# A change to a kernel

A Trainium2 kernel in raw Bass. Each change is traced through the code before it is run; then its result is given, and at the end why.

## The inputs

From the reference program:

~~~python
kernel_name = 'mk_xattn_seq_d2_seqx_r4_999e5a'
~~~

The reference program's inputs, by name, type and shape:

~~~text
x: float32 [1, 2048, 256]
ctx_768: float32 [1, 1601, 192]
L0_xattn_W_proj: float32 [192, 256]
L0_xattn_b_proj: float32 [256]
L0_xattn_g_state: float32 [256]
L0_xattn_beta_state: float32 [256]
L0_xattn_g_input: float32 [256]
L0_xattn_beta_input: float32 [256]
L0_xattn_g_out: float32 [256]
L0_xattn_beta_out: float32 [256]
L0_xattn_W_u: float32 [512, 256]
L0_xattn_b_u: float32 [256]
L0_xattn_W_r: float32 [512, 256]
L0_xattn_b_r: float32 [256]
L0_xattn_W_n: float32 [512, 256]
L0_xattn_b_n: float32 [256]
L1_xattn_ln1_g: float32 [256]
L1_xattn_ln1_b: float32 [256]
L1_xattn_ln2_g: float32 [256]
L1_xattn_ln2_b: float32 [256]
L1_xattn_ln3_g: float32 [256]
L1_xattn_ln3_b: float32 [256]
L1_xattn_sa_wq: float32 [256, 256]
L1_xattn_sa_bq: float32 [256]
L1_xattn_sa_wk: float32 [256, 256]
L1_xattn_sa_bk: float32 [256]
L1_xattn_sa_wv: float32 [256, 256]
L1_xattn_sa_bv: float32 [256]
L1_xattn_sa_wo: float32 [256, 256]
L1_xattn_sa_bo: float32 [256]
L1_xattn_ca_wq: float32 [256, 256]
L1_xattn_ca_bq: float32 [256]
L1_xattn_ca_wk: float32 [256, 192]
L1_xattn_ca_bk: float32 [256]
L1_xattn_ca_wv: float32 [256, 192]
L1_xattn_ca_bv: float32 [256]
L1_xattn_ca_wo: float32 [256, 256]
L1_xattn_ca_bo: float32 [256]
L1_xattn_mlp_w1: float32 [1024, 256]
L1_xattn_mlp_b1: float32 [1024]
L1_xattn_mlp_w2: float32 [256, 1024]
L1_xattn_mlp_b2: float32 [256]
~~~

## The kernel

This version passes the check below. Parts that the changes do not touch are left out, as marked.

~~~python
from contextlib import ExitStack
import numpy as np
import concourse.bass as bass
from concourse import mybir
F32 = mybir.dt.float32
F32R = mybir.dt.float32r
I32 = mybir.dt.int32
ALU = mybir.AluOpType
ACT = mybir.ActivationFunctionType
AX = mybir.AxisListType.X
P = 128
T = 2048
L = 1601
D = 256
CTX = 192
TILES = T // P
CHUNK = 512
CHUNKS = T // CHUNK
TPC = CHUNK // P
LT = -(-L // P)
LLAST = L - (LT - 1) * P
HEADS, HD = 16, 16
# ... lines 23 to 25 left out
HID = 4 * D
# ... lines 27 to 29 left out
NPART = 2
# ... lines 31 to 33 left out
HALF = 64
LPAD = L + 3
CW = CTX + 1
SUM = CTX - P
LAG = 2
RING = 4
# ... lines 40 to 52 left out
ROWS0 = ["L0_xattn_b_u", "L0_xattn_b_n", "L0_xattn_g_out", "L0_xattn_beta_out"]
# ... lines 54 to 72 left out
class Map:
# ... lines 74 to 80 left out
    def put(self, name, shape, dt, off):
        return self.nc.alloc_sbuf_tensor_at(name, shape, dt, offset=off)
    def new(self, name, shape, dt):
        return self.put(name, shape, dt, self.region(int(np.prod(shape[1:])) * 4))
# ... lines 85 to 91 left out
def wait(eng, s, value):
    if not isinstance(value, int) or value > 0:
        eng.wait_ge(s, value)
# ... lines 95 to 100 left out
def build(nc, ctx, d, out):
    def sem(name):
        return ctx.enter_context(nc.semaphore(name))
    m = Map(nc, -(-nc.sbuf_base // 32) * 32, nc.sbuf_usable_end)
# ... lines 105 to 110 stand in the diff
    small = m.new("small", [P, 288], F32)
    flag = m.new("flag", [1, 3], I32)
# ... lines 113 to 121 left out
    oW1 = m.region(2 * HID * 4)
# ... lines 123 to 139 left out
    SQ = s.new("SQ", [P, 2, CHUNK], F32)
    PARTS = s.new("PARTS", [P, 2, NPART, CHUNK], F32)
    R = s.new("R", [HEADS, CHUNK], F32)
    CAWQ = s.new("CAWQ", [P, 2, D], F32)
# ... lines 144 to 149 stand in the diff
    ctxT = s.new("ctxT", [P, 2, LPAD], F32)
    WQ = s.new("WQ", [P, 2, D], F32)
    s = Map(nc, oKST + 2 * T * 4, oV)
    CHI = s.new("CHI", [P, 2, LPAD], F32)
    CLO = s.new("CLO", [P, 2, LPAD], F32)
    CN = s.new("CN", [P, LT, 2 * CW], F32)
    WN = s.new("WN", [P, 2, D + 1], F32)
    QP = [m.put("QP0", [P, 4, CHUNK], F32, oP + 4 * CHUNK * 4), m.put("QP1", [P, 4, CHUNK], F32, oKST)]
    OC = m.put("OC", [P, 2, CHUNK], F32, oKST + 4 * CHUNK * 4)
    assert 6 * CHUNK <= 2 * LPAD
    PH = m.put("PH", [P, RING, CHUNK], F32, oV + T * 8)
    PL = m.put("PL", [P, RING, CHUNK], F32, oV + T * 8 + RING * CHUNK * 4)
    PEXP = m.put("PEXP", [P, RING, CHUNK], F32, oV + T * 8 + RING * CHUNK * 4)
    CAKV = m.put("CAKV", [P, 2, 2, D], F32, oP)
    CABV = m.put("CABV", [P, D], F32, oP + 4 * D * 4)
# ... lines 165 to 171 left out
    CN32 = m.put("CN32", [P, LT, CW], F32, oON)
# ... lines 173 to 180 left out
    PS = ctx.enter_context(nc.psum_tensor("PS", [P, 8, CHUNK], F32))
# ... lines 182 to 187 left out
    def col(name, c=0):
        i = 2 * COLS.index(name) + c
        return cols[:, i:i + 1]
# ... lines 191 to 194 left out
    BRH, NEGM, RS0, STAT, AG, NVAR, NA, NB, NY, NI = 0, 2, 8, 10, 40, 50, 54, 58, 62, 66
    KM, KMT, NCF, QM, QMT, TB, FM, MX = 70, 80, 82, 84, 92, 94, 97, 128
    AGX, NYX, MXP, NMX = 192, 224, 256, 272
    def sm(o, n=1, p=P):
        return small[0:p, o:o + n]
# ... lines 200 to 209 left out
    S = {n: sem(n) for n in names}
    CTX_PARTS = ((0, 2 * CHUNK), (2 * CHUNK, L - 2 * CHUNK))
    s_ctx = [sem(f"ctx_loaded{i}") for i in range(len(CTX_PARTS))]
# ... lines 213 to 222 left out
    NKS = (TILES, LT)
    KEYS = (T, L)
# ... lines 225 to 243 stand in the diff
        ks, qs = ([(kind, n * CHUNK, CHUNK, mm) for mm in range(2)] for kind in "kq")
        norms = [("norm", CHUNKS + 2 * n + i, CHUNK, 0) for i in range(2)]
        stage3.append([(10 * n + i,) + e for i, e in
# ... lines 247 to 261 left out
    def tile_at(k, behind):
        return k - behind if 0 <= k - behind < TILES else None
# ... lines 264 to 270 stand in the diff
        j = k % TPC
        if j == 0 or k // TPC + 1 >= CHUNKS:
# ... lines 273 to 283 stand in the diff
            return KPARTS[:, mm], S[f"k_parts_stored{mm}"], (i - CHUNKS) // 2
        n = i if i < CHUNKS else CHUNKS + (i - CHUNKS) // 2 if i < 3 * CHUNKS else i - CHUNKS
        return PARTS[:, mm], S[f"parts_stored{mm}"], n
    def wait_parts_stored(eng, n, kind=""):
        for mm in range(2):
            eng.wait_ge(S[f"{kind}parts_stored{mm}"], 16 * n)
    def events(a, first):
        NK = NKS[a]
# ... lines 292 to 314 left out
    @block.sync
    def _(sp):
# ... lines 317 to 335 stand in the diff
        sp.dma_start(headsum[:], d["headsum"]).then_inc(S["const_loaded"], 16)
        sp.dma_start(ident[:], d["ident"]).then_inc(S["const_loaded"], 16)
        sp.dma_start(spread[:], d["spread"]).then_inc(S["const_loaded"], 16)
        for i in range(len(ROWS0)):
            sp.dma_start(rows0[:, i, :], d["rows0"][i, :].partition_broadcast(P)).then_inc(S["const_loaded"], 16)
        sp.dma_start(WN[:, 0, :], d["Wr1"][0:P, :]).then_inc(S["w0_loaded"], 16)
        sp.dma_start(WN[0:SUM + 1, 1, :], d["Wr1"][P:CW, :]).then_inc(S["w0_loaded"], 16)
        sp.dma_start(X[:], d["x"].rearrange("(n p) d -> p n d", p=P)).then_inc(S["x_loaded"], 16)
        sp.dma_start(od, d["ones"]).then_inc(S["rows1_loaded"], 16)
        for i in range(len(ROWS1)):
            sp.dma_start(rows1[:, i, :], d["rows1"][i, :].partition_broadcast(P)).then_inc(S["rows1_loaded"], 16)
        for i, n in enumerate(("saq", "sak", "sav")):
            sp.dma_start(SAW[:, i], d[n].rearrange("(c p) n -> p c n", p=P)).then_inc(S["saw_loaded"], 16)
# ... lines 349 to 355 stand in the diff
            for odd in range(2):
                sp.dma_start(stack[odd * HALF + SROW:odd * HALF + NROW, pairs.start * T:pairs.stop * T],
                             od[:, pairs.start * T:pairs.stop * T]).then_inc(s_to, 16)
        def load_keys(g, cols_, s_to):
            for b, part in enumerate(KBLOCK):
                rows = kd[0][part, g * GH * HD:(g + 1) * GH * HD, cols_] \
                    .rearrange("(j two d) n -> two d j n", two=2, d=HD)
                for odd in range(2):
                    at_ = odd * HALF + b * HD
                    sp.dma_start(KST[0][at_:at_ + HD, 2 * g:2 * g + 2, cols_], rows[odd]).then_inc(s_to, 16)
# ... lines 366 to 480 left out
    def _(gp):
        gp.memset(ctxT[:, :, L:LPAD], 0.0).then_inc(S["pads_cleared"], 1)
# ... lines 483 to 489 stand in the diff
            buffer, stored, _ = part_buffer(u if place is None else place)
            gp.wait_ge(S["parts_ready"], u + 1)
            gp.sem_inc(S["pool_stepped"], 1)
            gp.dma_start(dst[:, mm * P:(mm + 1) * P, bass.ds(n, w)].rearrange("r p n -> p r n"),
                         buffer[:, :, 0:w]).then_inc(stored, 16)
        def store_shift(i, a, n):
            gp.wait_ge(S["shift_ready"], i + 1)
            gp.sem_inc(S["pool_stepped"], 1)
            gp.dma_start(sd[a][:, :, bass.ds(n, CHUNK)].rearrange("r h n -> h r n"), Rp[:]) \
                .then_inc(S["shift_stored"], 16)
        gp.wait_ge(S["ctx_taken_dve"], LT)
        gp.dma_start(vd, V[:, 0:LT].rearrange("p k h e -> p (k h e)")).then_inc(S["v_cross_stored"], 16)
# ... lines 502 to 504 left out
        gp.wait_ge(S["w0_loaded"], 80)
        gp.tensor_scalar(W0[:, 2, 0:2, :], W0[:, 2, 0:2, :], 0.5, None, ALU.mult).then_inc(S["w0_halved"], 1)
        for i in range(CHUNKS):
            if i == 1:
                gp.wait_ge(S["l0_pv"], STEPS)
                gp.memset(V[:, TILES // 2:TILES], 1.0).then_inc(S["v_cleared"], 1)
# ... lines 511 to 519 left out
        with gp.Fori(0, CHUNKS - 1) as c:
            for tt in range(TPC):
                gp.wait_ge(A[1]["out_ready"], c * TPC + tt + 1)
                gp.sem_inc(S["pool_stepped"], 1)
                gp.dma_start(out[bass.ds((c * TPC + tt) * P, P), :], XH[:, tt, :]) \
                    .then_inc(S["out_stored"], 16)
# ... lines 526 to 535 stand in the diff
            wait(act, stored, 16 * before)
# ... lines 537 to 543 stand in the diff
            q = QP[b % 2]
            if mm == 0:
                act.activation(q[:, 0, :].bitcast(F32R), PS[:, bank, :], ACT.Identity).then_inc(S["l0_q_hi"], 1)
            else:
                act.activation(q[0:HALF, 3, :].bitcast(F32R), PS[0:HALF, bank, :], ACT.Identity)
                act.activation(q[:, 2, :].bitcast(F32R), PS[:, bank, :], ACT.Identity).then_inc(S["l0_q_hi"], 1)
        def shift_row(b):
# ... lines 551 to 558 stand in the diff
            for c in range(2):
                ins = act.activation(CHI[:, c, n:n + w].bitcast(F32R), ctxT[:, c, n:n + w], ACT.Identity)
            ins.then_inc(S["ctx_hi"], 1)
# ... lines 562 to 578 stand in the diff
            act.wait_ge(S["ln1_T"], i + 1)
            for c in range(2):
# ... lines 581 to 589 left out
        def exps(n):
            kr = key_rows(1, n % LT)
            act.wait_ge(S["l0_scores"], n + 1)
            if n == 0:
                act.wait_ge(S["v_cross_stored"], 16)
            wait(act, S["l0_pv"], n + 1 - RING)
            act.activation(PH[0:kr, n % RING, :].bitcast(F32R), PS[0:kr, n % 2, :], ACT.Exp, scale=SCALE0)
            act.activation(PEXP[0:kr, n % RING, :], PS[0:kr, n % 2, :], ACT.Exp, scale=SCALE0) \
                .then_inc(S["l0_exp"], 1)
# ... lines 599 to 612 left out
        def state_hat(i):
            if i is None:
                return
            if i == 0:
                act.wait_ge(S["x_normed"], 1)
            act.activation(XHS[:, i % 2, 0, :], X[:, i, :], ACT.Identity, scale=sm(NYX + i), bias=sm(NMX + i))
# ... lines 619 to 628 left out
        def slot(k):
# ... lines 630 to 632 left out
            if b >= CHUNKS:
# ... lines 634 to 644 left out
                    candidate(g)
                qkv(LATE.get(k, ()))
# ... lines 647 to 667 stand in the diff
                    state_hat(tile_at(k, 3))
# ... lines 669 to 677 stand in the diff
                    candidate(g)
            if h is not None:
# ... lines 680 to 684 left out
        for a in range(2):
# ... lines 686 to 690 left out
            def chunk(c, first):
                for t in range(steps):
                    kr = key_rows(a, t % NK)
# ... lines 694 to 708 left out
            if a == 1:
# ... lines 710 to 720 left out
                for n in range(2 * units):
# ... lines 722 to 725 left out
                    act.activation(HIDT[:, i, half * END:(half + 1) * END],
                                   PS[:, END_HIDDEN[n % len(END_HIDDEN)], 0:END], ACT.Gelu,
                                   bias=col("L1_xattn_mlp_b1", i)).then_inc(at["unit_taken"], 1)
    @block.tensor
    def _(pe):
# ... lines 731 to 738 stand in the diff
        def take(bank, *released):
            if bank in held:
                pe.wait_ge(*held[bank])
            held[bank] = released
        def q_unit(b, mm):
            if mm == 0:
                pe.wait_ge(S["xt_loaded"], 16 * (b + 2))
            take(q_bank(b, mm), S["l0_q_lo"], 2 * b + mm + 1)
            for c in range(2):
                ins = pe.matmul(PS[:, q_bank(b, mm), :], WQ[:, c, mm * P:(mm + 1) * P], XT[:, c, :],
# ... lines 749 to 760 stand in the diff
            pe.matmul(PS[:, bank, 0:w], q[:, 0, tt * P:(tt + 1) * P].bitcast(F32R),
                      CHI[:, 0, n:n + w].bitcast(F32R), start=True, stop=False)
            pe.matmul(PS[:, bank, 0:w], q[:, 2, tt * P:(tt + 1) * P].bitcast(F32R),
                      CHI[:, 1, n:n + w].bitcast(F32R), start=False, stop=True).then_inc(S["l0_max"], 1)
        def max_rows(b):
            pe.wait_ge(S["l0_negmax"], b + 1)
            take(rows_bank(b), S["l0_shift"], b + 1)
            for tt in range(TPC):
# ... lines 769 to 802 stand in the diff
            for c in range(2):
                ins = pe.transpose(PS[:, 2, c * P:(c + 1) * P], XH1[:, i % 2, c * P:(c + 1) * P], ident[:])
            ins.then_inc(S["ln1_T"], 1)
        def qkv(entries):
            for u, kind, n, w, mm in entries:
                bank = qkv_bank(u)
# ... lines 809 to 822 left out
        def l0_scores(n):
            b, kt = divmod(n, LT)
            kr, q = key_rows(1, kt), QP[b % 2]
            keys = slice(kt * P, kt * P + kr)
            if n == 0:
                pe.wait_ge(S["ctx_lo"], 1)
# ... lines 829 to 832 left out
            out_ = PS[0:kr, n % 2, :]
            pe.matmul(out_, CHI[:, 0, keys].bitcast(F32R), q[:, 0, :].bitcast(F32R), start=True, stop=False)
            pe.matmul(out_, CHI[:, 0, keys].bitcast(F32R), q[:, 1, :].bitcast(F32R), start=False, stop=False)
            pe.matmul(out_, CLO[:, 0, keys].bitcast(F32R), q[:, 0, :].bitcast(F32R), start=False, stop=False)
# ... lines 837 to 846 stand in the diff
                for bank in (4, 5):
                    take(bank, S["l0_oc"], b + 1)
            hi, lo = PH[0:kr, n % RING, :].bitcast(F32R), PL[0:kr, n % RING, :].bitcast(F32R)
# ... lines 850 to 855 left out
        def route(i):
# ... lines 857 to 862 stand in the diff
            pe.matmul(PS[:, 6, 0:D + 1], OC[0:SUM + 1, 1, tt * P:(tt + 1) * P], WN[0:SUM + 1, 1, :],
# ... lines 864 to 871 left out
        def gates(i):
            pe.wait_ge(S["l0_concat"], i + 1)
            wait(pe, S["l0_candz"], i)
# ... lines 875 to 973 left out
        for a in range(2):
# ... lines 975 to 984 left out
            def general(f):
# ... lines 986 to 988 left out
                def one(c):
                    for g in range(GROUPS):
                        pe.wait_ge(G[f]["q"], 16 * QLOADS * (c * GROUPS + g + 1))
                        for j in range(GH):
                            for tt in range(TPC):
                                if g or j or tt:
                                    pe.wait_ge(G[f]["max"], (c * GROUPS + g) * GH * TPC + j * TPC + tt)
                                lo, pair = (j % 2) * HALF, 2 * g + j // 2
# ... lines 997 to 1026 left out
            def scores(c, n, first):
                h = c * steps * 2 + n
                t, half = n // 2, n % 2
                g, kt = t // NK, t % NK
                kr = key_rows(a, kt)
# ... lines 1032 to 1044 left out
                for jj in range(2):
                    lo = jj * HALF
# ... lines 1047 to 1050 left out
            def pv(c, t):
                g, kt = t // NK, t % NK
                kr = key_rows(a, kt)
# ... lines 1054 to 1077 left out
            def piece(kind, i, q, part, at=at):
                first, last = part == 0, part == PARTS_OF[kind] - 1
                def share(n):
                    w = n // PARTS_OF[kind]
                    return range(part * w, (part + 1) * w)
                if kind == "y":
                    if i == 0 and first:
                        pe.wait_ge(at["normed"], (q + 1) * GP)
                        pe.wait_ge(at["wop"], 16)
                    for g in share(GP):
                        ins = pe.matmul(PS[:, 7, 0:D], ONF[:, g, i * P:(i + 1) * P], WOP[:, g, :],
                                        start=(g == 0), stop=(g == GP - 1))
                    if last:
                        ins.then_inc(at["y"], 1)
                if kind == "h":
                    pe.wait_ge(at["hat"], q + 1)
                    for tt in range(TPC):
                        ins = pe.transpose(PS[:, 7, tt * P:(tt + 1) * P],
                                           XH[:, tt, i * P:(i + 1) * P], ident[:])
                    ins.then_inc(at["hT"], 1)
                if kind in ("u", "m"):
                    if first:
                        pe.wait_ge(at["hc"], 2 * q + 2)
                    for c in share(2):
                        ins = pe.matmul(PS[:, 7, :], (CAWQ if kind == "u" else W1)[:, c, i * P:(i + 1) * P],
                                        HC[:, c, :], start=(c == 0), stop=(c == 1))
                    if last:
                        ins.then_inc(at["unit"], 1)
                if kind == "n":
                    norm(3 * CHUNKS + q, CHUNK, 7, share(2))
                if kind == "o":
                    if first:
                        pe.wait_ge(at["gelu"], q + 1)
                    for k in share(HID // P):
                        ins = pe.matmul(PS[:, 7, 0:D], HIDT[:, k, i * P:(i + 1) * P], W2[:, k, :],
                                        start=(k == 0), stop=(k == HID // P - 1))
                    if last:
                        ins.then_inc(at["mlp"], 1)
# ... lines 1116 to 1199 left out
    def _(ve):
# ... lines 1201 to 1219 left out
        def two(dst, src, link):
            link(ve.tensor_copy(dst[0].bitcast(F32R), src))
            return ve.tensor_tensor(dst[1].bitcast(F32R), src, dst[0], ALU.subtract)
# ... lines 1223 to 1229 stand in the diff
            ve.wait_ge(S["parts_ready"], u + 1)
        def lower_parts(u, w, mm):
            ve.wait_ge(S["squares"], u + 1)
            hi, lo = (part_buffer(u)[0][:, r, 0:w] for r in range(NPART))
            ve.tensor_tensor(lo.bitcast(F32R), lo, hi, ALU.subtract).then_inc(S["parts_ready"], 1)
            ve.wait_ge(S["parts_ready"], u + 1)
        def k_norm(i, a, n, w, bank=6):
            ve.wait_ge(S["norms"], i + 1)
            ve.tensor_reduce(sm(KM + 4 * a + n, 1, HEADS), PS[0:HEADS, bank, 0:w], AX, ALU.max) \
                .then_inc(S["norms_taken"], 1)
            ve.wait_ge(S["norms_taken"], i + 1)
            if n == CHUNKS - 1:
                ch(ve.tensor_reduce(sm(KMT + a, 1, HEADS), sm(KM + 4 * a, 4, HEADS), AX, ALU.max))
                ch(ve.tensor_scalar(sm(NCF + a, 1, HEADS), sm(KMT + a, 1, HEADS), -1.0 / (2 * AMGM), None,
                                    ALU.mult))
# ... lines 1245 to 1248 left out
        def q_norm(i, n, bank):
# ... lines 1250 to 1252 left out
            ve.tensor_reduce(small[0:HEADS, bass.ds(QM + n, 1)], PS[0:HEADS, bank, :], AX, ALU.max) \
                .then_inc(S["norms_taken"], 1)
            ve.wait_ge(S["norms_taken"], i + 1)
            shift_rows(CHUNKS + n)
        def v_features(n, kr):
            return V[0:kr, n, :, :].rearrange("p (b r) (q e) -> p b (r q) e", r=2, e=HD)[:, :, 0:4:3, :]
        def q_lo(b, mm):
            ve.wait_ge(S["l0_q_hi"], 2 * b + mm + 1)
            bank, q = q_bank(b, mm), QP[b % 2]
            if mm == 0:
                ins = ve.tensor_tensor(q[:, 1, :].bitcast(F32R), PS[:, bank, :], q[:, 0, :], ALU.subtract)
            else:
                ins = ve.tensor_tensor(q[HALF:P, 2, :].bitcast(F32R), PS[HALF:P, bank, :], q[HALF:P, 2, :],
# ... lines 1266 to 1311 stand in the diff
            for i in tiles:
                ins = ve.bn_stats(sm(96 + 6 * i, 6), X[:, i, :])
            ch(ins)
            if tiles.stop < TILES:
                return
            for i in range(TILES):
                ins = ve.bn_aggr(sm(AGX + 2 * i, 2), sm(96 + 6 * i, 6))
            ch(ins)
            rsqrt(TILES, ch, ag=AGX, y=sm(NYX, TILES), tmp=(128, 144, 160, 176))
            mean = sm(AGX, 2 * TILES).rearrange("p (n two) -> p n two", two=2)[:, :, 0:1].rearrange("p n o -> p (n o)")
            ve.scalar_tensor_tensor(out=sm(NMX, TILES), in0=mean, scalar=-1.0, in1=sm(NYX, TILES),
                                    op0=ALU.mult, op1=ALU.mult).then_inc(S["x_normed"], 1)
# ... lines 1324 to 1327 left out
        def qkv(entries):
            for u, kind, n, w, mm in entries:
# ... lines 1330 to 1334 left out
                elif kind == "norm":
# ... lines 1336 to 1338 left out
                    ve.tensor_reduce(sm(QM + c, 1, HEADS), PS[0:HEADS, qkv_bank(u), :], AX, ALU.max) \
                        .then_inc(S["norms_taken"], 1)
                    ve.wait_ge(S["norms_taken"], n + 1)
                elif kind == "v":
# ... lines 1343 to 1346 left out
                    if n == TILES // 2:
                        ve.wait_ge(S["v_cleared"], 2)
                    ve.tensor_tensor(v_features(n, P),
                                     PS[:, qkv_bank(u), 0:D].rearrange("p (b r e) -> p b r e", r=2, e=HD),
                                     row("L1_xattn_sa_bv").rearrange("p (b r e) -> p b r e", r=2, e=HD),
                                     ALU.add).then_inc(S["v_unit_taken"], 1)
# ... lines 1353 to 1358 stand in the diff
                             ALU.subtract).then_inc(S["l0_lo"], 1)
        def norms(r, f, h):
# ... lines 1361 to 1409 left out
        def slot(k):
# ... lines 1411 to 1421 left out
            if j == 0:
                more = b + 1 < CHUNKS
                lower(n)
                if more:
                    q_lo(b + 1, 0)
                lower(n + 1)
                gates(g)
                if more:
                    q_lo(b + 1, 1)
                lower(n + 2)
                norms(r, f, h)
                finish(f)
                candidate(g)
                lower(n + 3)
                if k == 0:
                    x_stats(range(0, 6))
                return
            ms = max_share(k)
            def maxima(i):
# ... lines 1441 to 1443 left out
                    negmax(b + 1)
            lower(n)
            maxima(0)
            norms(r, f, h)
            maxima(1)
            maxima(2)
            lower(n + 1)
            gates(g)
            maxima(3)
            if j == TPC - 1:
                maxima(4)
            finish(f)
            lower(n + 2)
            if j < TPC - 1:
# ... lines 1458 to 1465 stand in the diff
                qkv(stage3[DENSE[k]])
        for a in range(2):
            NK, at = NKS[a], A[a]
            def decide(f):
                _, c0, n = DECIDES[f]
                _, column_ready, made = decision(f)
                ve.wait_ge(S["norms_taken"], (3 + a) * CHUNKS if f != 1 else 4 * CHUNKS - 1)
# ... lines 1473 to 1548 left out
            def piece(kind, i, q, a=a, at=at):
                if kind in "yo":
                    xt = X[:, bass.ds(q * TPC + i, 1), :].rearrange("p o d -> p (o d)")
                if kind == "y":
                    ve.wait_ge(at["y"], q * TPC + i + 1)
                    ve.tensor_tensor(XH[:, i, :], PS[:, 7, 0:D], row(("L1_xattn_sa_bo", "L1_xattn_ca_bo")[a]),
                                     ALU.add).then_inc(at["y_taken"], 1)
                    ve.wait_ge(at["y_taken"], q * TPC + i + 1)
                    ch(ve.tensor_tensor(xt, XH[:, i, :], xt, ALU.add))
                    stats(xt, i, ch)
                if kind == "h":
                    ln = ("L1_xattn_ln2_", "L1_xattn_ln3_")[a]
                    ve.wait_ge(at["hT"], 2 * q + i + 1)
                    ve.tensor_scalar(HC[:, i, :], PS[:, 7, :], col(ln + "g", i), col(ln + "b", i),
                                     ALU.mult, ALU.add).then_inc(at["hc"], 1)
                    ve.wait_ge(at["hc"], 2 * q + i + 1)
                if kind == "u":
                    ve.wait_ge(at["unit"], 2 * q + i + 1)
                    wait(ve, S[f"parts_stored{i}"], 16 * (CQ // 2 + q - CHUNKS))
                    ve.tensor_scalar(PARTS[:, i, 1, :], PS[:, 7, :], col("L1_xattn_ca_bq", i), None, ALU.add) \
                        .then_inc(at["unit_taken"], 1)
                    ve.wait_ge(at["unit_taken"], 2 * q + i + 1)
                    parts(CQ // 2 + q, CHUNK, i)
                if kind == "n":
                    q_norm(3 * CHUNKS + q, q, 7)
                if kind == "m":
                    ve.wait_ge(at["unit"], HID // P * q + i + 1)
                    ve.tensor_scalar(HIDT[:, i, :], PS[:, 7, :], col("L1_xattn_mlp_b1", i), None, ALU.add) \
                        .then_inc(at["unit_taken"], 1)
                    ve.wait_ge(at["unit_taken"], HID // P * q + i + 1)
                if kind == "o":
                    ve.wait_ge(at["mlp"], q * TPC + i + 1)
                    ve.tensor_tensor(XH[:, i, :], PS[:, 7, 0:D], row("L1_xattn_mlp_b2"), ALU.add) \
                        .then_inc(at["mlp_taken"], 1)
                    ve.wait_ge(at["mlp_taken"], q * TPC + i + 1)
                    ve.tensor_tensor(XH[:, i, :], XH[:, i, :], xt, ALU.add).then_inc(at["out_ready"], 1)
                    ve.wait_ge(at["out_ready"], q * TPC + i + 1)
# ... lines 1586 to 1656 left out
def kernel(**inputs):
# ... lines 1658 to 1681 left out
    headsum = _np.zeros((P, 2, HEADS), _np.float32)
    spread = _np.zeros((P, P), _np.float32)
    for p in range(P):
        for half in range(2):
# ... lines 1686 to 1688 left out
    data.update(headsum=headsum, spread=spread, ident=_np.eye(P, dtype=_np.float32), ones=ones)
# ... lines 1690 to 1699 left out
~~~

## The check

Each version is built for the chip and then run in the instruction-level simulator with its race detector on. The run must end, and the outputs must be finite and agree with the reference within bounds. A version can fail by a data race, a semaphore race, a deadlock, NaN or inf, wrong values, a read of memory that it has not written, or a refusal by the build. The simulator fills memory that was never written with NaN and refuses most reads of bytes that still belong to an earlier tile.

## Change 1, to the kernel above

~~~diff
--- before.py
+++ after.py
@@ -105,6 +105,7 @@
     ident = m.new("ident", [P, P], F32)
     spread = m.new("spread", [P, P], F32)
     headsum = m.new("headsum", [P, 2, HEADS], F32)
+    headR = m.new("headR", [P, 2, HEADS], F32)
     cols = m.new("cols", [P, NCOL + 2], F32)
     rows1 = m.new("rows1", [P, len(ROWS1), D], F32)
     X = m.new("X", [P, TILES, D], F32)
@@ -144,6 +145,7 @@
     NQ = m.put("NQ", [P, CHUNK], F32, oQST + 7 * CHUNK * 4)
     KPARTS = m.put("KPARTS", [P, 2, NPART, CHUNK], F32, oW1)
     ONES = m.put("ONES", [P, LPAD], F32, oW1)
+    KA = m.put("KA", [P, 3, D], F32, oW1)
     hF = m.put("hF", [P, 2, 2 * CHUNK], F32, oP)
     SAW = m.put("SAW", [P, 3, 2, D], F32, oXH)
     s = Map(nc, oKST, oV)
@@ -225,19 +227,19 @@
     def key_rows(a, kt):
         return min(P, KEYS[a] - kt * P)
     CK, SQK, CQ = 0, 2 * CHUNKS, 6 * CHUNKS
-    def numbered(entries):
-        out, u = [], 0
-        for e in entries:
-            out.append((None if e[0] in ("norm", "max") else u,) + e)
-            u += e[0] not in ("norm", "max")
-        return out
     pcs = pieces(L)
-    stage1 = [("v", kt, 0, 0) for kt in range(LT)]
-    for i, (n, w) in enumerate(pcs):
-        stage1 += [("k", n, w, mm) for mm in range(2)]
-        stage1 += [("max", i * len(pcs) + p, 0, 0) for p in range(len(pcs))]
-        stage1 += [("norm", i, w, 0)]
-    stage1 = numbered(stage1)
+    MAXES = TPC * len(pcs)
+    FIRST_MAX = [(tt, p) for half in range(2) for tt in range(TPC) for p in (2 * half, 2 * half + 1)]
+    START = [("v", n) for n in range(6)]
+    for n in range(6, LT):
+        START += [("max", 2 * (n - 6)), ("max", 2 * (n - 6) + 1), ("v", n)]
+    START += [("max", n) for n in range(2 * (LT - 6), MAXES)]
+    CONTEXT_KEYS = {1: [("k", 0)], 2: [("k", 1)], 4: [("norm", 0), ("k", 2)], 5: [("k", 3)],
+                    7: [("norm", 1), ("k", 4)], 8: [("k", 5)], 10: [("norm", 2), ("k", 6)], 11: [("k", 7)],
+                    12: [("norm", 3)]}
+    CONTEXT_ORDER = [e for n in sorted(CONTEXT_KEYS) for e in CONTEXT_KEYS[n]]
+    def context_bank(e):
+        return 6 + CONTEXT_ORDER.index(e) % 2
     stage3, taken3, done3 = [], [], []
     for n in range(CHUNKS):
         vs = [("v", kt, 0, 0) for kt in range(n * TPC, (n + 1) * TPC)]
@@ -264,7 +266,9 @@
     def q_bank(b, mm):
         return 2 + mm if b else 4 + mm
     def max_bank(m):
-        return 2 + m % 2 if m >= TPC * len(pcs) else (4, 5, 7)[m % 3]
+        return 2 + m % 2 if m >= MAXES else (4, 5, 7)[m % 3]
+    def max_tile(m):
+        return FIRST_MAX[m] if m < MAXES else divmod(m % MAXES, len(pcs))
     def rows_bank(b):
         return 2 if b else 4
     def max_share(k):
@@ -273,11 +277,6 @@
             return []
         first = (k // TPC + 1) * TPC * len(pcs)
         return [first + m for m in ((0, 1, 2, 3, 4, 5), (6, 7, 8, 9, 10, 11), (12, 13, 14, 15))[j - 1]]
-    def taken(u):
-        kinds = [e[1] for e in stage1 if e[0] is not None]
-        if kinds[u] == "k":
-            return S["squares"], kinds[:u + 1].count("k")
-        return S["ctx_taken_dve"], kinds[:u + 1].count("v")
     def part_buffer(u):
         i, mm = u // 2, u % 2
         if CHUNKS <= i < 3 * CHUNKS and (i - CHUNKS) % 2 == 0:
@@ -317,19 +316,23 @@
         def load_xt(b):
             sp.dma_start(XT[:], d["xT"].rearrange("(c p) t -> p c t", p=P)[:, :, b * CHUNK:(b + 1) * CHUNK]) \
                 .then_inc(S["xt_loaded"], 16)
-        sp.dma_start(WQ[:], d["Wq"].rearrange("(c p) n -> p c n", p=P)).then_inc(S["xt_loaded"], 16)
-        load_xt(0)
-        for i, (n, w) in enumerate(CTX_PARTS):
+        def load_context(i):
+            n, w = CTX_PARTS[i]
             sp.dma_start(ctxT[:, 0, n:n + w], d["ctxT"][0:P, n:n + w]).then_inc(s_ctx[i], 16)
             for half in range(2):
                 sp.dma_start(ctxT[half * HALF:(half + 1) * HALF, 1, n:n + w], d["ctxT"][P:CTX, n:n + w]) \
                     .then_inc(s_ctx[i], 16)
-            if i == 0:
-                for j, name in ((1, "cav"), (0, "cak")):
-                    sp.dma_start(CAKV[:, j, 0], d[name][0:P, :]).then_inc(S["cakv_loaded"], 16)
-                    sp.dma_start(CAKV[0:HALF, j, 1], d[name][P:CTX, :]).then_inc(S["cakv_loaded"], 16)
-                sp.dma_start(CABV[:], d["cabv"].partition_broadcast(P)).then_inc(S["cakv_loaded"], 16)
-                sp.dma_start(cols[:], d["cols"]).then_inc(S["cols_loaded"], 16)
+        sp.dma_start(WQ[:], d["Wq"].rearrange("(c p) n -> p c n", p=P)).then_inc(S["xt_loaded"], 16)
+        load_xt(0)
+        load_context(0)
+        sp.dma_start(CAKV[:, 1, 0], d["cav"][0:P, :]).then_inc(S["cakv_loaded"], 16)
+        sp.dma_start(CAKV[0:HALF, 1, 1], d["cav"][P:CTX, :]).then_inc(S["cakv_loaded"], 16)
+        sp.dma_start(CABV[:], d["cabv"].partition_broadcast(P)).then_inc(S["cakv_loaded"], 16)
+        load_context(1)
+        sp.dma_start(CAKV[:, 0, 0], d["cak"][0:P, :]).then_inc(S["cols_loaded"], 16)
+        for half in range(2):
+            sp.dma_start(CAKV[half * HALF:(half + 1) * HALF, 0, 1], d["cak"][P:CTX, :]).then_inc(S["cols_loaded"], 16)
+        sp.dma_start(cols[:], d["cols"]).then_inc(S["cols_loaded"], 16)
         sp.dma_start(CN32[:, 0:LT - 1, :], d["ctx1"][0:(LT - 1) * P, :].rearrange("(k p) n -> p k n", p=P)) \
             .then_inc(S["cn_loaded"], 16)
         sp.dma_start(CN32[0:LLAST, LT - 1, :], d["ctx1"][(LT - 1) * P:L, :]).then_inc(S["cn_loaded"], 16)
@@ -349,7 +352,7 @@
         sp.dma_start(CAWQ[:], d["caq"].rearrange("(c p) n -> p c n", p=P)).then_inc(S["saw_loaded"], 16)
         sp.wait_ge(S["l0_q"], 2)
         load_xt(1)
-        sp.wait_ge(S["ctx_lo"], 1)
+        sp.wait_ge(S["ctx_lo"], 2)
         for i, n in enumerate(("Wu", "Wr", "Wn")):
             sp.dma_start(W0[:, i], d[n].rearrange("(c p) n -> p c n", p=P)).then_inc(S["w0_loaded"], 16)
         def load_ones(pairs, s_to):
@@ -483,7 +486,7 @@
         gp.wait_ge(S["pads_cleared"], 1)
         gp.memset(ONES[SUM:SUM + 1, :], 1.0).then_inc(S["pads_cleared"], 1)
         gp.wait_ge(S["pads_cleared"], 2)
-        gp.memset(CAKV[HALF:P, :, 1, :], 0.0).then_inc(S["pads_cleared"], 1)
+        gp.memset(CAKV[HALF:P, 1, 1, :], 0.0).then_inc(S["pads_cleared"], 1)
         gp.wait_ge(S["pads_cleared"], 3)
         gp.memset(V[:], 1.0).then_inc(S["v_cleared"], 1)
         def store_parts(u, dst, n, w, mm, place=None):
@@ -526,10 +529,6 @@
         gp.wait_ge(S["out_stored"], 16 * (TILES - TPC))
     @block.scalar
     def _(act):
-        act.wait_ge(S["cols_loaded"], 16)
-        for c in range(2):
-            act.mul(sm(BRH + c), col("L0_xattn_b_r", c), 0.5).then_inc(S["half_bias"], 1)
-        act.wait_ge(S["half_bias"], 2)
         def split(u, bank, w, mm, bias):
             wait(act, S["parts_ready"], u - 1)
             buffer, stored, before = part_buffer(u)
@@ -537,7 +536,7 @@
             wait(act, S["norms"], u // 2)
             act.activation(buffer[:, 1, 0:w], PS[:, bank, 0:w], ACT.Identity, bias=bias)
             act.activation(buffer[:, 0, 0:w].bitcast(F32R), PS[:, bank, 0:w], ACT.Identity, bias=bias)
-            act.activation(SQ[:, mm, 0:w], PS[:, bank, 0:w], ACT.Square, bias=bias).then_inc(S["squares"], 1)
+            act.activation(SQ[:, mm, 0:w].bitcast(F32R), PS[:, bank, 0:w], ACT.Square, bias=bias).then_inc(S["squares"], 1)
         def q_hi(b, mm):
             act.wait_ge(S["l0_q"], 2 * b + mm + 1)
             bank = q_bank(b, mm)
@@ -551,8 +550,7 @@
             act.wait_ge(S["l0_rows"], b + 1)
             act.activation(QP[b % 2][SUM:SUM + 1, 3, :].bitcast(F32R), PS[SUM:SUM + 1, rows_bank(b), :],
                            ACT.Identity).then_inc(S["l0_shift"], 1)
-        act.wait_ge(S["pads_cleared"], 2)
-        act.activation(CLO[SUM:SUM + 1, 1, :].bitcast(F32R), ONES[SUM:SUM + 1, :], ACT.Identity)
+        act.wait_ge(S["pads_cleared"], 1)
         for i, (n, w) in enumerate(CTX_PARTS):
             act.wait_ge(s_ctx[i], 48)
             w += (LPAD - L) * (i == 1)
@@ -562,17 +560,25 @@
             if i == 0:
                 for mm in range(2):
                     q_hi(0, mm)
+        act.wait_ge(S["pads_cleared"], 2)
+        act.activation(CLO[SUM:SUM + 1, 1, :].bitcast(F32R), ONES[SUM:SUM + 1, :], ACT.Identity)
         act.wait_ge(S["cn_loaded"], 32)
         act.activation(CN[:, 0:LT - 1, 0:CW].bitcast(F32R), CN32[:, 0:LT - 1, :], ACT.Identity)
         act.activation(CN[0:LLAST, LT - 1, 0:CW].bitcast(F32R), CN32[0:LLAST, LT - 1, :], ACT.Identity) \
             .then_inc(S["ctx_hi"], 1)
-        split_unit = CK
-        for u, kind, n, w, mm in stage1:
-            if kind == "k":
-                act.wait_ge(S["ctx_unit"], u + 1)
-                split(split_unit, u % 4, w, mm, col("L1_xattn_ca_bk", mm))
-                split_unit += 1
+        act.wait_ge(S["cols_loaded"], 64)
+        for c in range(2):
+            ins = act.activation(KA[:, 2 * c, :].bitcast(F32R), CAKV[:, 0, c, :], ACT.Identity)
+        ins.then_inc(S["ctx_hi"], 1)
+        for c in range(2):
+            act.mul(sm(BRH + c), col("L0_xattn_b_r", c), 0.5).then_inc(S["half_bias"], 1)
+        act.wait_ge(S["half_bias"], 2)
         shift_row(0)
+        def context_keys(n):
+            for e in CONTEXT_KEYS.get(n, ()):
+                if e[0] == "k":
+                    act.wait_ge(S["ctx_unit"], LT + e[1] + 1)
+                    split(CK + e[1], context_bank(e), pcs[e[1] // 2][1], e[1] % 2, col("L1_xattn_ca_bk", e[1] % 2))
         def h_taken(i):
             if i >= 2 * TPC:
                 act.wait_ge(S["qkv_unit"], done3[10 * (i // TPC - 2) + 9])
@@ -647,21 +653,24 @@
                 if h is not None:
                     h_taken(h)
                 return
-            exps(n)
+            def piece(n):
+                exps(n)
+                context_keys(n)
+            piece(n)
             if j == 0 and b + 1 < CHUNKS:
                 q_hi(b + 1, 0)
-            exps(n + 1)
+            piece(n + 1)
             if j == 0 and b:
                 routed_out(b - 1)
             if g is not None:
                 reset(g)
             if j == 0 and b + 1 < CHUNKS:
                 q_hi(b + 1, 1)
-            exps(n + 2)
+            piece(n + 2)
             if g is not None:
                 update(g)
             if j == 0:
-                exps(n + 3)
+                piece(n + 3)
                 if g is not None:
                     candidate(g)
                 if k >= TPC - 1:
@@ -669,9 +678,9 @@
                 if r is not None:
                     concat(r)
             else:
-                state_hat(tile_at(k, 3))
                 if j == TPC - 1 and b + 1 < CHUNKS:
                     shift_row(b + 1)
+                state_hat(tile_at(k, 3))
                 if r is not None:
                     concat(r)
                 if g is not None:
@@ -731,8 +740,8 @@
         def norm(i, w, bank, halves=range(2)):
             pe.wait_ge(S["squares"], 2 * (i + 1))
             for mm in halves:
-                ins = pe.matmul(PS[0:HEADS, bank, 0:w], headsum[:, mm, :], SQ[:, mm, 0:w],
-                                start=(mm == 0), stop=(mm == 1))
+                ins = pe.matmul(PS[0:HEADS, bank, 0:w + w % 2], headR[:, mm, :].bitcast(F32R),
+                                SQ[:, mm, 0:w + w % 2].bitcast(F32R), start=(mm == 0), stop=(mm == 1))
             if 1 in halves:
                 ins.then_inc(S["norms"], 1)
         held = {}
@@ -749,12 +758,12 @@
                                 start=(c == 0), stop=(c == 1))
             ins.then_inc(S["l0_q"], 1)
         def max_piece(m):
-            b, tt, p = m // (TPC * len(pcs)), m // len(pcs) % TPC, m % len(pcs)
+            b, (tt, p) = m // MAXES, max_tile(m)
             n, w = pcs[p]
             w += w % 2
-            if m == 0:
-                pe.wait_ge(S["ctx_hi"], len(CTX_PARTS))
-            if m % (TPC * len(pcs)) == 0:
+            if b == 0:
+                pe.wait_ge(S["ctx_hi"], 1 + p // 2)
+            if m % MAXES == 0:
                 pe.wait_ge(S["l0_q_lo"], 2 * b + 2)
             bank, q = max_bank(m), QP[b % 2]
             take(bank, S["l0_max_taken"], m + 1)
@@ -769,34 +778,45 @@
                 ins = pe.matmul(PS[SUM:SUM + 1, rows_bank(b), tt * P:(tt + 1) * P], sm(NEGM + tt), ident[:],
                                 start=True, stop=True)
             ins.then_inc(S["l0_rows"], 1)
+        def context_value(kt):
+            if kt == 0:
+                pe.wait_ge(S["cakv_loaded"], 48)
+                pe.wait_ge(S["pads_cleared"], 3)
+            if kt * P % (2 * CHUNK) == 0:
+                pe.wait_ge(s_ctx[kt * P // (2 * CHUNK)], 48)
+            take(kt % 4, S["ctx_taken_dve"], kt + 1)
+            kr = key_rows(1, kt)
+            for c in range(2):
+                ins = pe.matmul(PS[0:kr, kt % 4, 0:D], ctxT[:, c, kt * P:kt * P + kr], CAKV[:, 1, c, :],
+                                start=(c == 0), stop=(c == 1))
+            ins.then_inc(S["ctx_unit"], 1)
         for mm in range(2):
             q_unit(0, mm)
-        pe.wait_ge(S["cakv_loaded"], 80)
-        pe.wait_ge(S["pads_cleared"], 3)
-        for u, kind, n, w, mm in stage1:
+        for kind, n in START:
             if kind == "max":
                 max_piece(n)
-                continue
-            if kind == "norm":
-                if n == 0:
-                    pe.wait_ge(S["const_loaded"], 16 * (3 + len(ROWS0)))
-                wait(pe, S["norms_taken"], n)
-                norm(n, w, 6)
-                continue
-            if kind == "v" and n * P % (2 * CHUNK) == 0:
-                pe.wait_ge(s_ctx[n * P // (2 * CHUNK)], 48)
-            take(u % 4, *taken(u))
-            for c in range(2):
-                if kind == "k":
-                    ins = pe.matmul(PS[:, u % 4, 0:w], CAKV[:, 0, c, mm * P:(mm + 1) * P], ctxT[:, c, n:n + w],
-                                    start=(c == 0), stop=(c == 1))
-                else:
-                    kr = key_rows(1, n)
-                    ins = pe.matmul(PS[0:kr, u % 4, 0:D], ctxT[:, c, n * P:n * P + kr], CAKV[:, 1, c, :],
-                                    start=(c == 0), stop=(c == 1))
-            ins.then_inc(S["ctx_unit"], 1)
-        pe.wait_ge(S["norms_taken"], CHUNKS)
+            else:
+                context_value(n)
+        pe.wait_ge(S["const_loaded"], 16 * (3 + len(ROWS0)))
         max_rows(0)
+        def context_keys(n):
+            for e in CONTEXT_KEYS.get(n, ()):
+                bank, i = context_bank(e), e[1]
+                if e[0] == "norm":
+                    take(bank, S["norms_taken"], i + 1)
+                    norm(i, pcs[i][1], bank)
+                    continue
+                take(bank, S["squares"], i + 1)
+                if i == 0:
+                    pe.wait_ge(S["ctx_lo"], 3)
+                (n_, w), mm = pcs[i // 2], slice(i % 2 * P, (i % 2 + 1) * P)
+                out_, keys = PS[:, bank, 0:w + w % 2], slice(n_, n_ + w + w % 2)
+                pe.matmul(out_, KA[:, 0, mm].bitcast(F32R), CHI[:, 0, keys].bitcast(F32R), start=True, stop=False)
+                pe.matmul(out_, KA[:, 1, mm].bitcast(F32R), CHI[:, 0, keys].bitcast(F32R), start=False, stop=False)
+                pe.matmul(out_, KA[:, 0, mm].bitcast(F32R), CLO[:, 0, keys].bitcast(F32R), start=False, stop=False)
+                pe.matmul(out_, KA[:, 2, mm].bitcast(F32R), CHI[:, 1, keys].bitcast(F32R), start=False, stop=False)
+                pe.matmul(out_, KA[0:HALF, 2, mm].bitcast(F32R), CLO[0:HALF, 1, keys].bitcast(F32R),
+                          start=False, stop=True).then_inc(S["ctx_unit"], 1)
         def h_transposed(i):
             pe.wait_ge(S["ln1_hat"], i + 1)
             take(2, S["ln1_taken"], i + 1)
@@ -837,10 +857,13 @@
             pe.matmul(out_, CHI[:, 1, keys].bitcast(F32R), q[:, 2, :].bitcast(F32R), start=False, stop=False)
             pe.matmul(out_, CLO[0:SUM + 1, 1, keys].bitcast(F32R), q[0:SUM + 1, 3, :].bitcast(F32R),
                       start=False, stop=True).then_inc(S["l0_scores"], 1)
+            context_keys(n)
         def l0_pv(n):
             if n < 0:
                 return
             b, kt = divmod(n, LT)
+            if n == 0:
+                pe.wait_ge(S["ctx_lo"], 2)
             kr, first, last = key_rows(1, kt), kt == 0, kt == LT - 1
             pe.wait_ge(S["l0_lo"], n + 1)
             if first:
@@ -857,6 +880,7 @@
             b, tt = divmod(i, TPC)
             if i == 0:
                 pe.wait_ge(S["w0_loaded"], 80)
+                pe.wait_ge(S["norms_taken"], CHUNKS)
             pe.wait_ge(S["l0_oc"], b + 1)
             wait(pe, S["l0_hat"], i)
             pe.matmul(PS[:, 6, 0:D + 1], OC[:, 0, tt * P:(tt + 1) * P], WN[:, 0, :], start=True, stop=False)
@@ -1223,7 +1247,7 @@
         def parts(i, w, mm):
             u = 2 * i + mm
             hi, lo = (PARTS[:, mm, r, 0:w] for r in range(NPART))
-            ve.tensor_tensor(SQ[:, mm, 0:w], lo, lo, ALU.mult).then_inc(S["squares"], 1)
+            ve.tensor_tensor(SQ[:, mm, 0:w].bitcast(F32R), lo, lo, ALU.mult).then_inc(S["squares"], 1)
             ve.wait_ge(S["squares"], u + 1)
             ch(ve.tensor_copy(hi.bitcast(F32R), lo))
             ve.tensor_tensor(lo.bitcast(F32R), lo, hi, ALU.subtract).then_inc(S["parts_ready"], 1)
@@ -1266,46 +1290,51 @@
                                        ALU.subtract)
             ins.then_inc(S["l0_q_lo"], 1)
         def max_taken(m):
-            p = m % len(pcs)
+            b, (tt, p) = m // MAXES, max_tile(m)
             ve.wait_ge(S["l0_max"], m + 1)
-            ve.tensor_reduce(sm(MXP + m % (TPC * len(pcs))), PS[:, max_bank(m), 0:pcs[p][1]], AX, ALU.max) \
+            ve.tensor_reduce(sm(MXP + tt * len(pcs) + p), PS[:, max_bank(m), 0:pcs[p][1]], AX, ALU.max) \
                 .then_inc(S["l0_max_taken"], 1)
         def negmax(b):
             ve.wait_ge(S["l0_max_taken"], (b + 1) * TPC * len(pcs))
             ve.tensor_reduce(sm(NEGM, TPC), sm(MXP, TPC * len(pcs)).rearrange("p (t n) -> p t n", t=TPC), AX, ALU.max,
                              negate=True).then_inc(S["l0_negmax"], 1)
-        ve.wait_ge(S["const_loaded"], 16 * (3 + len(ROWS0)))
-        ve.wait_ge(S["cakv_loaded"], 80)
-        for mm in range(2):
-            q_lo(0, mm)
-        split_unit = CK
-        for u, kind, n, w, mm in stage1:
-            if kind == "norm":
-                k_norm(n, 1, n, w)
+        for kind, n in START:
             if kind == "max":
                 max_taken(n)
-            if kind == "k":
-                if n == 0 and mm == 0:
-                    ve.wait_ge(S["ctx_hi"], len(CTX_PARTS))
-                    ve.tensor_tensor(CLO[:, 0, 0:L].bitcast(F32R), ctxT[:, 0, 0:L], CHI[:, 0, 0:L], ALU.subtract)
-                    ve.tensor_tensor(CLO[0:SUM, 1, 0:L].bitcast(F32R), ctxT[0:SUM, 1, 0:L], CHI[0:SUM, 1, 0:L],
-                                     ALU.subtract)
-                    ve.wait_ge(S["ctx_hi"], len(CTX_PARTS) + 1)
-                    ve.tensor_tensor(CN[:, 0:LT - 1, CW:2 * CW].bitcast(F32R), CN32[:, 0:LT - 1, :],
-                                     CN[:, 0:LT - 1, 0:CW], ALU.subtract)
-                    ve.tensor_tensor(CN[0:LLAST, LT - 1, CW:2 * CW].bitcast(F32R), CN32[0:LLAST, LT - 1, :],
-                                     CN[0:LLAST, LT - 1, 0:CW], ALU.subtract).then_inc(S["ctx_lo"], 1)
-                lower_parts(split_unit, w, mm)
-                split_unit += 1
-            if kind == "v":
-                ve.wait_ge(S["ctx_unit"], u + 1)
-                kr = key_rows(1, n)
-                if n == 0:
-                    ve.wait_ge(S["v_cleared"], 1)
-                ve.tensor_tensor(v_features(n, kr), PS[0:kr, u % 4, 0:D].rearrange("p (b r e) -> p b r e", r=2, e=HD),
-                                 CABV[0:kr].rearrange("p (b r e) -> p b r e", r=2, e=HD),
-                                 ALU.add).then_inc(S["ctx_taken_dve"], 1)
+                continue
+            if n == 4:
+                for mm in range(2):
+                    q_lo(0, mm)
+            ve.wait_ge(S["ctx_unit"], n + 1)
+            kr = key_rows(1, n)
+            if n == 0:
+                ve.wait_ge(S["v_cleared"], 1)
+            ve.tensor_tensor(v_features(n, kr), PS[0:kr, n % 4, 0:D].rearrange("p (b r e) -> p b r e", r=2, e=HD),
+                             CABV[0:kr].rearrange("p (b r e) -> p b r e", r=2, e=HD),
+                             ALU.add).then_inc(S["ctx_taken_dve"], 1)
         negmax(0)
+        ve.wait_ge(S["ctx_hi"], len(CTX_PARTS))
+        ve.tensor_tensor(CLO[:, 0, :].bitcast(F32R), ctxT[:, 0, :], CHI[:, 0, :], ALU.subtract)
+        ve.tensor_tensor(CLO[0:SUM, 1, :].bitcast(F32R), ctxT[0:SUM, 1, :], CHI[0:SUM, 1, :], ALU.subtract) \
+            .then_inc(S["ctx_lo"], 1)
+        ve.wait_ge(S["ctx_hi"], len(CTX_PARTS) + 1)
+        ve.tensor_tensor(CN[:, 0:LT - 1, CW:2 * CW].bitcast(F32R), CN32[:, 0:LT - 1, :],
+                         CN[:, 0:LT - 1, 0:CW], ALU.subtract)
+        ve.tensor_tensor(CN[0:LLAST, LT - 1, CW:2 * CW].bitcast(F32R), CN32[0:LLAST, LT - 1, :],
+                         CN[0:LLAST, LT - 1, 0:CW], ALU.subtract).then_inc(S["ctx_lo"], 1)
+        ve.wait_ge(S["const_loaded"], 16 * (3 + len(ROWS0)))
+        ve.tensor_copy(headR[:].bitcast(F32R), headsum[:])
+        ve.wait_ge(S["ctx_hi"], len(CTX_PARTS) + 2)
+        ve.tensor_tensor(KA[:, 1, :].bitcast(F32R), CAKV[:, 0, 0, :], KA[:, 0, :], ALU.subtract)
+        ve.tensor_tensor(KA[HALF:P, 2, :].bitcast(F32R), CAKV[HALF:P, 0, 1, :], KA[HALF:P, 2, :],
+                         ALU.subtract).then_inc(S["ctx_lo"], 1)
+        def context_keys(n):
+            for e in CONTEXT_KEYS.get(n, ()):
+                i = e[1]
+                if e[0] == "norm":
+                    k_norm(i, 1, i, pcs[i][1], context_bank(e))
+                else:
+                    lower_parts(CK + i, pcs[i // 2][1], i % 2)
         def x_stats(tiles):
             if tiles.start == 0:
                 ve.wait_ge(S["x_loaded"], 16)
@@ -1353,6 +1382,7 @@
                 else:
                     lower_parts(SQK + 4 * (n // CHUNK) + 2 * "kq".index(kind) + mm, w, mm)
         def lower(n):
+            context_keys(n - 1)
             kr = key_rows(1, n % LT)
             ve.wait_ge(S["l0_exp"], n + 1)
             ve.tensor_tensor(PL[0:kr, n % RING, :].bitcast(F32R), PEXP[0:kr, n % RING, :], PH[0:kr, n % RING, :],
@@ -1458,8 +1488,8 @@
                 maxima(4)
             candidate(g)
             maxima(5)
-            if k < TPC:
-                x_stats((None, range(6, 10), range(10, 14), range(14, 16))[k])
+            if k < TPC - 1:
+                x_stats((None, range(6, 12), range(12, 16))[k])
         for k in range(SLOTS):
             slot(k)
             if k in DENSE:
~~~

### Trace

1. Hunks in order.
- `headR` is added (128 bytes per partition).
- `KA` is put at `oW1`, beside `ONES` and `KPARTS`.
- `stage1`, `numbered` and `taken` give way to `START`, `FIRST_MAX`, `CONTEXT_KEYS` and `context_bank` (banks 6, 7).
- `max_tile` is added.
- SP splits the loads: `cakv_loaded` reaches 48 and `cols_loaded` reaches 64; the W0 load waits `ctx_lo` 2.
- Pool clears only `CAKV[HALF:P, 1, 1]`.
- ACT: `SQ` becomes F32R, the CLO ones row moves, `KA` is written (`ctx_hi` 4), and key splits move into slots.
- PE: `norm` uses F32R, V and max interleave, and key matmuls are F32R after scores.
- DVE: START loop, `ctx_lo` in three steps, `headR`, the low part of `KA`, `context_keys` inside `lower`, and a new `x_stats` split.

2. START counts. Values 0 to 5 come first; n=6..12 adds max 0..13 and seven values; then max 14, 15 follow. That is 13 values and 16 maxima. `FIRST_MAX` runs (0,0),(0,1),(1,0)...(3,1),(0,2)...(3,3), which is 16 distinct pairs. DVE writes `MXP + tt*4 + p`, so `negmax` reads all 16 cells. For p=0,1 PE waits `ctx_hi` 1, and for p=2,3 it waits 2. The body of `pieces` is left out; four 512-based pieces end the second at 1024, inside `CTX_PARTS[0]`.

3. Does the prologue lock up? PE issues q units in banks 4 and 5, then values in kt%4. Value 4 takes bank 0, waiting `ctx_taken_dve` 1. DVE takes values 0..3, then `q_lo`, which needs `l0_q_hi` 2 from ACT. ACT reaches that after context part 0 alone. PE's max 0 waits `l0_q_lo` 2 after issuing value 5, whose bank 1 needs taken 2. DVE has passed that. Max 0, 1, 2 use banks 4, 5, 7 and `take` covers the q units in 4 and 5. No cycle.

4. Loads. `CAKV[:,1,0]`, `CAKV[0:64,1,1]` and `CABV` make 48, and PE waits 48 plus `pads_cleared` 3 for the zero half. DVE lost its direct wait but reads `CABV` only after `ctx_unit` 1, which follows PE's wait. `cols_loaded` gets 16+32+16 = 64 and ACT waits 64. A leftover wait for 16 in unprinted lines would be a problem; none is printed.

5. Does `KA` tread on `ONES`? `KA` takes 3072 bytes at `oW1`, and row 64 of `ONES` shares them. Pool's memset is awaited by `pads_cleared` 2; ACT copies the row to `CLO`, runs the CN copies, then writes `KA`. The Trainium skill (PSUM page) calls ScalarE's queue strict FIFO, so the older read precedes the write. `KPARTS` shares the region too, but its units begin at i=4, and `split` waits `parts_ready` and `norms`, which only follow the eight context units. Those are past PE's `KA` reads.

6. `KA` contents. Slot 0 is high of rows 0..127 and slot 1 its low part. Slot 2 is high of rows 128..191 in both halves, then DVE replaces partitions 64..127 by the low part, reading matching partitions. The upper half of `ctxT[:,1]` is the same 64 rows duplicated. The five products sum hi·hi, lo·hi, hi·lo for both parts; only lo·lo is dropped. Both `CAKV` halves are loaded before ACT passes 64, and DVE passes `ctx_hi` 4. PE waits `ctx_lo` 3 at key 0.

7. Pads. The last piece of 65 widens to 66, so columns 1536..1601 are read. `ctxT` pads are zeroed before `CHI` (`pads_cleared` 1), and `CLO` is now subtracted over all of LPAD. In `norm`, column 65 of `SQ` was written by 512-wide squares and is finite and rounded. The extra PSUM column is not reduced. `headR` is copied by DVE before the op that raises `ctx_lo` to 3, and the first norm is after that.

8. Could scores read `CLO[64]` before ACT writes it? `ctx_lo` 1 follows only `ctx_hi` 2, and the row copy now comes after that. Scores also read row 64 of `QP0`, made by `shift_row(0)` later in ACT's FIFO. The wait on that, in the lines between `ctx_lo` and `out_`, is not printed; QP0's row has needed it all along. ACT's order then covers the `CLO` row. CN is covered by `ctx_lo` 2 at pv 0.

9. Banks 6 and 7 by hand: k0→6, k1→7, norm0→6, k2→7, k3→6, norm1→7, k4→6, k5→7, norm2→6, k6→7, k7→6, norm3→7. k1 takes 7 from a max through `l0_max_taken`. norm0 waits `squares` 1 then 2; k2 waits `squares` 2; k3 waits `norms_taken` 1; k4 waits `squares` 4; k7 waits `norms_taken` 3; norm3 waits `squares` 7 then 8. `route(0)`, which uses bank 6 without `take`, gained `norms_taken` 4, which implies k7 was read and norm3 was reduced. Scores' banks 0 and 1 are free because `max_rows(0)` waits `l0_negmax`, after every value was taken.

10. Slot deadlock. At n=4 ACT's k2 split waits `parts_ready` 1 (DVE before `lower(2)`), `norms` 1 (PE before k2) and a Pool store. At n=5 PE's k3 needs `norms_taken` 1; DVE does it before `lower(5)`, needing only `l0_exp` 5 earlier, which ACT posts before its split. `context_keys(12)` on DVE precedes `lower(13)`, while route 0 comes later, behind `l0_pv(13)`, which waits for that `lower(13)`. ACT waits `ctx_unit` 13+i+1, matching PE's single increments. Pool's store loop lines are left out, but its numbering by unit is unchanged.

11. Reused memory. `QP1` and `OC` lie over `ctxT`. ACT writes `QP1` only after `l0_scores` 1, which follows `ctx_lo` 1 and all PE value matmuls; keys no longer read `ctxT`. SP's W0 load waits for 2, keeping the old meaning of both CLO and CN finished.

12. `x_stats` covers 0..5, 6..11, 12..15 in slots 0, 1, 2, so `x_normed` comes before `state_hat(0)` in slot 3. Moving `shift_row` ahead of `state_hat` adds no cross wait in a circle. Rounded squares alter a softmax shift slightly.

13. Weighing: no certain fault appears. The riskiest access is `CLO` row 64 in the first score, closed by the shift row's later place in ACT's queue; next is bank 6 at `route(0)`, closed by `norms_taken` 4. Residual risk sits in unprinted waits. The forecast is a pass.

Verdict before the run: it passes the check (chance of passing: 77 in 100).

### Result

The version failed with a data race.

~~~text
RaceCondition: Single-core race (core 0)
WRITE(KA_80) without proper synchronization with prior op READ(ONES_79) which is Activation instruction #8, but this WRITE is only synchronized with Activation instructions through #0.
Prior Instruction I-1164 : ACT Activation wait:S[pads_cleared]>=2 out=[dt.float32r@CLO_86_set+206916:[[3208, 1], [1, 1604]]] in=[dt.float32@ONES_79_set+102656:[[1604, 1], [1, 1604]], 0, 1, 0] func=ActivationFunctionType.Identity 
Current Instruction I-1169 : ACT Activation wait:S[cols_loaded]>=64 out=[dt.float32r@KA_80_set:[[768, 128], [1, 256]]] in=[dt.float32@CAKV_95_set:[[1024, 128], [1, 256]], 0, 1, 0] func=ActivationFunctionType.Identity 
~~~

## Trying a fix

The write `KA_80` (I-1169, ACT, after `cols_loaded`>=64) overlies the read `ONES_79` (I-1164, ACT instruction #8), which feeds `CLO` row 64. The change set this off by putting `KA` at `oW1`: partition 64 of `KA` holds 3072 of the row's 6416 bytes. Step 5 named the overlap but accepted queue order. The detector asks for a completed semaphore, and ACT's waits reach only its #0. `pads_cleared` covers Pool's memset, `cols_loaded` covers SP's loads. One repair is to make ACT wait on an increment that the read or a later ACT compute instruction makes. The second CN copy follows it and raises `ctx_hi` from 2 to 3, so a wait for `len(CTX_PARTS) + 1` before the `KA` loop serves with no new memory or count. `KPARTS` comes later, behind `ctx_unit`, so it needs no mending.

~~~diff
--- before.py
+++ after.py
@@ -568,4 +568,5 @@
             .then_inc(S["ctx_hi"], 1)
         act.wait_ge(S["cols_loaded"], 64)
+        act.wait_ge(S["ctx_hi"], len(CTX_PARTS) + 1)
         for c in range(2):
             ins = act.activation(KA[:, 2 * c, :].bitcast(F32R), CAKV[:, 0, c, :], ACT.Identity)
~~~

Both `KA` writes now come after `ctx_hi` 3, which the CN copy posts after the `ONES` read, so the reported pair is ordered. The awaited increments stand earlier in ACT's own program and need nothing from later code, so no circle arises. The increment to 4 comes after the wait, so it is no semaphore race. No count or space total changes. The remaining risk is a second fault hidden behind this one, in the key slots or in unprinted waits. Chance of passing: 76 in 100.

The patched version deadlocked.

~~~text
DeadlockException: Deadlock detected!
simulate(): machine quiescent with 42 timeline(s) still parked — deadlock:
  core 0 I-1220: parked on SemWait { wait: SyncWait { sync_type: semaphore, id: 119, ant_name: Some("ctx_unit"), wait_mode: sem_ge_imm, wait_value: Some(17), wait_reg: None }, receive_overhead_ns: 4 }
  core 0 I-13255: parked on SemWait { wait: SyncWait { sync_type: semaphore, id: 137, ant_name: Some("l0_max"), wait_mode: sem_ge_imm, wait_value: Some(19), wait_reg: None }, receive_overhead_ns: 7 }
  core 0 I-13257: parked on DeviceAcquire { device: Engine { engine: DVE, component: WAIT_STAGE }, role: OTHER, parts: DeviceParts { mask: 65535, mode: 0 } }
  core 0 I-13259: parked on DeviceAcquire { device: Engine { engine: DVE, component: WAIT_STAGE }, role: OTHER, parts: DeviceParts { mask: 65535, mode: 0 } }
[cut]
~~~

### A second try, on top of the first

The race is gone; a deadlock it hid now shows. `ctx_unit`>=17 is ACT's wait for key 3 (13+3+1) at n=5. `l0_max`>=19 is DVE's `max_taken(18)` in slot 1. PE's line is cut. At n=5 PE's key 3 takes bank 6 back from norm 0, waiting `norms_taken` 1. The change put DVE's `context_keys(n - 1)` at the head of `lower(n)`, so norm 0 (n=4) is reduced in `lower(5)`, after `maxima(2)`. PE likely issues max 18 only after `l0_scores(5)`, so PE and DVE wait on each other. Step 10 missed those maxima. DVE must serve n=4 before any maximum of slot 1: calling `context_keys(n)` at the end of `lower(n)` does so, and likewise for n=7 and n=10, the other slots that open with a norm.

~~~diff
--- before.py
+++ after.py
@@ -1384,9 +1384,9 @@
                     lower_parts(SQK + 4 * (n // CHUNK) + 2 * "kq".index(kind) + mm, w, mm)
         def lower(n):
-            context_keys(n - 1)
             kr = key_rows(1, n % LT)
             ve.wait_ge(S["l0_exp"], n + 1)
             ve.tensor_tensor(PL[0:kr, n % RING, :].bitcast(F32R), PEXP[0:kr, n % RING, :], PH[0:kr, n % RING, :],
                              ALU.subtract).then_inc(S["l0_lo"], 1)
+            context_keys(n)
         def norms(r, f, h):
             if r is not None:
~~~

DVE then posts `norms_taken` 1 in `lower(4)`, needing only PE's norm 0 and key 2, issued right after `l0_scores(4)`, and ACT's split after `exps(4)`. PE's key 3 can proceed, then max 18. The same holds at n=7 and n=10. Counts and the order of norms and units are unchanged. The new risk is DVE waiting earlier for ACT's splits and Pool's stores; by the printed order those need only earlier DVE work. Unprinted lines of PE's slot and Pool's loop keep some doubt. Chance of passing: 77 in 100.

The patched version passed the check.

The pass confirms both orders together: `KA` after the `ONES` read, and `norms_taken` 1 before `max_taken(18)`. The patched version was not run on a chip. It cures both faults. It gives up ACT's overlap of the `CN` copy with the `KA` copies, and DVE serves key work sooner. "before any maximum of slot 1" asks too much: before `max_taken(18)` would do. PE's slot order and Pool's loop were guessed at.

## Why change 1 failed

The race's rule comes from its message: issue order on ACT does not order a write after an earlier read, so a wait on a counted increment or an explicit drain has to. In the passing kernel no `KA` existed.

Harm on a chip from this race is unlikely (not run). The Trainium skill's PSUM page calls ScalarE strict FIFO, and its ScalarE page gives about 93 ns of overlap, against a 2316-element `CN` copy between the two. Here the checker is stricter than those pages.

The second fault's rule: where an engine frees a resource late in its program, nothing before that point may wait for work that the other engine issues only after its own wait for the resource. Before the change, the context's key units and norms all ran in the `stage1` loops, ahead of the slots, with maxima in one order on both engines. The Trainium skill's page on hangs lists unsatisfiable semaphore waits as a cause, so this fault is not one of the checker alone.

The trace in hindsight. Step 5 found the overlap and the exact pair, then closed it with "calls ScalarE's queue strict FIFO, so the older read precedes the write". It assumed that queue order satisfies the race detector between two ACT instructions. The printed code argues otherwise: ACT raises `half_bias` and waits for 2 on its own engine before going on, and DVE waits on its own `squares` and `parts_ready`.

Step 10 also went wrong. It said that DVE serves norm 0 before `lower(5)`, "needing only `l0_exp` 5 earlier", and left out `maxima(0)` to `maxima(2)`, which stand between `lower(4)` and `lower(5)` in DVE's slot. Each of them needs a matmul from PE.

Step 13 ranked `CLO` row 64 as the riskiest access, then bank 6, and returned to neither of the two faults. Step 8's reliance on ACT's order for the `CLO` row was not reported. In the patched version the wait for `ctx_hi` 3 stands before `shift_row(0)` too, so it covers that copy as well.

To carry over. When a new tile is laid over a buffer that the same engine read earlier, look for a wait that proves the read completed before the first write. FIFO issue on ScalarE did not satisfy this race detector, and here the waits on DMA semaphores between the two, `cn_loaded` and `cols_loaded`, say nothing of the read. When work moves into interleaved slots, list everything each engine waits for between two steps of it: here three maxima stood ahead of the norm that freed PE's bank.
